# A change to a kernel

A Trainium2 kernel in raw Bass. Each change is traced through the code before it is run; then its result is given, and at the end why.

## The inputs

From the reference program:

~~~python
kernel_name = 'mk_adaln_attn_ffn_d2_seqx_r8_00ec2e'
~~~

The reference program's inputs, by name, type and shape:

~~~text
x: float32 [4, 256, 256]
fside_BxSxS_0: float32 [4, 256, 256]
cond_512: float32 [4, 64]
L0_cond_w: float32 [256]
L0_cond_u: float32 [256]
L0_attn_Wq: float32 [256, 256]
L0_attn_bq: float32 [256]
L0_attn_Wk: float32 [256, 256]
L0_attn_bk: float32 [256]
L0_attn_Wv: float32 [256, 256]
L0_attn_bv: float32 [256]
L0_attn_Wo: float32 [256, 256]
L0_attn_bo: float32 [256]
L0_cond2_w: float32 [256]
L0_cond2_u: float32 [256]
L0_ffn_W1: float32 [1024, 256]
L0_ffn_b1: float32 [1024]
L0_ffn_W2: float32 [256, 1024]
L0_ffn_b2: float32 [256]
L1_cond_w: float32 [256]
L1_cond_u: float32 [256]
L1_attn_Wq: float32 [256, 256]
L1_attn_Wk: float32 [256, 256]
L1_attn_Wv: float32 [256, 256]
L1_attn_Wb: float32 [256, 16]
L1_attn_bb: float32 [16]
L1_attn_Wo: float32 [256, 256]
L1_cond2_w: float32 [256]
L1_cond2_u: float32 [256]
L1_ffn_wg: float32 [256, 8]
L1_ffn_fc1_w: float32 [8, 256, 1024]
L1_ffn_fc1_b: float32 [8, 1024]
L1_ffn_fc2_w: float32 [8, 1024, 256]
L1_ffn_fc2_b: float32 [8, 256]
~~~

## The kernel

This version passes the check below. Parts that the changes do not touch are left out, as marked.

~~~python
from contextlib import ExitStack
import numpy as np
import concourse.bass as bass
from concourse import mybir
F32 = mybir.dt.float32
F32R = mybir.dt.float32r
BF16 = mybir.dt.bfloat16
I32 = mybir.dt.int32
ALU = mybir.AluOpType
ACT = mybir.ActivationFunctionType
AX = mybir.AxisListType
P = 128
B, T, D = 4, 256, 256
N = B * T
CT = D // P
H = 16
HD = D // H
HALF = HD // 2
QT = T // P
VW = HD + 1
NW = 2
NV = 3
GH = 4
NG = H // GH
GHS = (4, 2)
NGS = tuple(H // g for g in GHS)
HID = 1024
MT = HID // P
E = 8
CAP = 2 * N // E
TD = 64
NT = N // P
BLK = 32
NB = P // BLK
NS = T // BLK
HQ = 4
Q4 = H // HQ
QP = Q4 // 2
KG = 5
KP = 4
NK = 3
VB = Q4 * HD + Q4
RUNS_Q = ((0, 1), (0, 2), (1, 3), (0, 1))
RUNS_K = ((0, 2), (0, 2), (0, 1), (2, 3))
SROWS = sum(hi - lo for lo, hi in RUNS_Q) * HD
MROWS = SROWS + 2
MASKED = -1e30
NO_KEY = 1e20
TWO_BF16_ONES = float(np.array([0x3F803F80], np.uint32).view(np.float32)[0])
EXP30 = float(np.exp(np.float32(30.0)))
ROUND = 12582912.0
QMAX = 7.0
THRESHOLD = 0.05
SCORE_SCALE = 1.0 / HD ** 0.5
PRODUCTS = ((0, 0), (0, 1), (1, 0))
RINGS = {
    ("proj", 0): ("big", ("act", "dve")), ("proj", 1): ("mid", ("dve",)), ("vproj", None): ("mid", ("act", "dve")),
    ("scores", 0): ("big", ("dve",)), ("scores", 1): ("mid", ("dve",)),
    ("probs", 0): ("big", ("act",)), ("probs", 1): ("mid", ("act",)),
    ("kscores", None): ("mid", ("act",)), ("kdiag", None): ("mid", ("act",)), ("kprobs", None): ("mid", ("act",)),
    ("pv", 0): ("big", ("act",)), ("pv", 1): ("mid", ("act",)),
    ("otr", 0): ("big", ("dve",)), ("otr", 1): ("mid", ("dve",)),
    ("oT", 0): ("big", ("act",)), ("oT", 1): ("mid", ("act",)),
    ("wo", 0): ("big", ("dve",)), ("wo", 1): ("mid", ("dve",)),
    ("fc1", None): ("big", ("act",)), ("fc2", None): ("big", ("act",)),
    ("ytok", None): ("big", ("act",)), ("xtok", None): ("big", ("dve",)), ("dispT", None): ("small", ("dve",)),
    ("up", None): ("big", ("dve",)), ("down", None): ("small", ("dve",)),
    ("max", None): ("small", ("act",)), ("kmax", None): ("small", ("act",)),
    ("solve", None): ("small", ("dve",)),
    ("route", None): ("small", ("dve",)), ("rank", None): ("small", ("dve",)),
}
BANKS = {"big": ((0, 1, 2), (3, 4, 5)), "mid": ((0, 1), (2, 3)), "small": ((6,), (7,))}
def ring_of(step):
    if (step[0], None) in RINGS:
        return RINGS[step[0], None]
    return RINGS.get((step[0], step[1] if len(step) > 1 else None))
def group_blocks(g):
    return {0: (7,), 1: (0, 6), 2: (1, 5), 3: (2, 4), 4: (3,)}[g]
def later_blocks(g):
    return {0: (0,), 1: (1, 6), 2: (2, 5), 3: (3, 4)}[g]
def spread(chain, ahead):
    o = []
    for i, unit in enumerate(chain):
        o += [unit] + ahead[i * len(ahead) // len(chain):(i + 1) * len(ahead) // len(chain)]
    return o
def first_layer():
    units = [(0, 2), (1, 0), (0, 3), (1, 1), (2, 0), (2, 1), (1, 2), (3, 0), (2, 2), (1, 3), (3, 1), (2, 3), (3, 2), (3, 3)]
    stream = [("wkv", *units[0])]
    for i, unit in enumerate(units):
        stream += [("wkv", *units[i + 1])] if i + 1 < len(units) else []
        stream += [("back", *unit), ("weigh", *unit)]
    stream = iter(stream)
    order, vector = [], []
    def both(*steps):
        order.extend(steps)
        vector.extend(steps)
    def others(*steps):
        order.extend(steps)
    def vec(*steps):
        vector.extend(steps)
    def recur(n=1):
        for _ in range(n):
            step = next(stream)
            both(step)
            if step[0] == "wkv":
                both(("scale", *step[1:]))
    both(("keys", 0), ("values", 0), ("wkv", 0, 0), ("scale", 0, 0), ("keys", 1), ("back", 0, 0), ("weigh", 0, 0), ("gate", 0, 0))
    others(("proj", 0, 0))
    both(("values", 1), ("wkv", 0, 1), ("scale", 0, 1), ("back", 0, 1))
    vec(("proj", 0, 0))
    both(("split", 0, 0), ("weigh", 0, 1), ("gate", 0, 1))
    others(("proj", 0, 1))
    both(("keys", 2), ("keys", 3), ("values", 2))
    recur(1)
    vec(("proj", 0, 1))
    both(("values", 3), ("largest", 0), ("split", 0, 1), ("scores", 0, 0, 0), ("largest", 1), ("scores", 0, 0, 1))
    recur(2)
    both(("scores", 0, 0, 2), ("limit", 0), ("scores", 0, 0, 3), ("minus", 0, 0), ("max", 0, 0))
    recur(1)
    both(("ternary", 0), ("limit", 1))
    recur(1)
    both(("ternary", 1))
    for b in range(B):
        nxt, third, last = b + 1 < B, b + 2 < B, b - 1
        both(("probs", 0, b, 0))
        if nxt:
            both(("scores", 0, b + 1, 0))
        if b:
            both(("oT", 0, last))
        recur()
        both(("probs", 0, b, 1))
        if nxt:
            both(("scores", 0, b + 1, 1))
        if b:
            others(("wo", 0, last))
        recur()
        if b:
            vec(("wo", 0, last))
            both(("gate", 1, last))
        both(("probs", 0, b, 2))
        if nxt:
            both(("scores", 0, b + 1, 2))
        if third:
            both(("gate", 0, b + 2))
        recur()
        both(("probs", 0, b, 3))
        if nxt:
            both(("scores", 0, b + 1, 3), ("minus", 0, b + 1))
        if third:
            others(("proj", 0, b + 2))
        recur()
        if b:
            others(("fc1", last, 0), ("fc1", last, 1))
        if nxt:
            others(("max", 0, b + 1))
        if b == 0:
            both(("alpha", 0), ("alpha", 1))
        recur()
        if third:
            vec(("proj", 0, b + 2))
        both(("pv", 0, b))
        recur()
        if third:
            both(("split", 0, b + 2))
        if b:
            others(("fc2", last))
        others(("otr", 0, b))
        recur()
        if b:
            vec(("fc2", last))
        vec(("otr", 0, b))
        recur()
    last = B - 1
    both(("oT", 0, last))
    recur()
    both(("wo", 0, last), ("gate", 1, last))
    others(("fc1", last, 0), ("fc1", last, 1), ("fc2", last))
    for step in stream:
        both(step)
        if step[0] == "wkv":
            both(("scale", *step[1:]))
    vec(("fc2", last))
    both(("quant",))
    return order, vector
def make_order():
    def groups(kind, layer, b):
        n = {"kscores": KG, "kprobs": KP}.get(kind, NGS[layer])
        return [(kind, layer, b, j) for j in range(n)]
    o = first_layer()[0]
    def keys_then_queries(b):
        return [("proj", 1, b, 1), ("split", 1, b, 1), ("proj", 1, b, 0), ("split", 1, b, 0)]
    o += [("requant", 0), ("gate", 2, 0)] + keys_then_queries(0) + [("qload", 0), ("vproj", 0), ("requant", 1), ("gate", 2, 1)]
    o += keys_then_queries(1) + [("qload", 1), ("vproj", 1), ("requant", 2), ("requant", 3), ("gate", 2, 2)]
    o += groups("kscores", 1, 0) + [("kmax", 1, 0)] + groups("scores", 1, 0)[:4] + [("kdiag", 0), ("den", 0), ("blocks", 0)]
    o += groups("kprobs", 1, 0) + groups("scores", 1, 0)[4:] + [("minus", 1, 0), ("max", 1, 0)]
    o += groups("kscores", 1, 1) + [("kmax", 1, 1)] + keys_then_queries(2)
    o += groups("probs", 1, 0) + [("qload", 2), ("kdiag", 1)] + groups("kprobs", 1, 1) + [("vproj", 2)]
    def one_each(steps):
        return [[step] for step in steps]
    def queries(b):
        return one_each(groups("scores", 1, b)) + [[("minus", 1, b), ("max", 1, b)]]
    def out(b):
        return [[("oT", 1, b)], [("wo", 1, b), ("gate", 3, b)]]
    p1, p2, p3 = (one_each(groups("probs", 1, b)) for b in range(1, B))
    ahead = [queries(1) + one_each(groups("kscores", 1, 2)) + [[("kmax", 1, 2)], [("gate", 2, 3)], [("proj", 1, 3, 1), ("split", 1, 3, 1)],
                                                             [("proj", 1, 3, 0), ("split", 1, 3, 0)], [("vproj", 3)], [("kdiag", 2)]],
             [[("otr", 1, 0)]] + p1[:3] + [[("oT", 1, 0)]] + p1[3:6] + out(0)[1:] + p1[6:] + [[("qload", 3)]]
             + one_each(groups("kscores", 1, 3)) + [[("kmax", 1, 3)]] + queries(2)[:4] + [[("kdiag", 3)]] + queries(2)[4:],
             [[("otr", 1, 1)]] + p2[:3] + [[("oT", 1, 1)]] + p2[3:6] + out(1)[1:] + p2[6:] + queries(3),
             [[("otr", 1, 2)]] + p3[:3] + [[("oT", 1, 2)]] + p3[3:6] + out(2)[1:] + p3[6:]]
    for b in range(B):
        solve = [[("inverse", b)] + ([("den", b + 1), ("blocks", b + 1)] if b + 1 < B else []) + [("solve", b, 0, 0), ("solve", b, 0, 1)]]
# ... lines 213 to 215 left out
        if b + 2 < B:
            o += groups("kprobs", 1, b + 2)[:3]
        o += [("pv", 1, b)]
        if b + 2 < B:
            o += groups("kprobs", 1, b + 2)[3:]
    o += [("otr", 1, B - 1)] + sum(out(B - 1), [])
    o += [("route",)] + [("ytok", i) for i in range(B)] + [("choice", 0), ("rank", 0), ("choice", 1), ("rank", 1)]
    o += [("xtok", i) for i in range(B)]
# ... lines 224 to 231 left out
ORDER = make_order()
def lag(order):
    o, held, solving = [], [], False
    for step in order:
        chain = step[0] in ("inverse", "update", "solve", "den", "blocks")
        if step[0] == "inverse":
            solving = True
        if solving and not chain:
            if step[0:2] == ("gate", 2):
                o.append(step)
                continue
            if step[0] == "minus" or step[0] == "kscores" and step[3] == KG - 1:
                o += held + [step]
                held = []
                continue
            if ring_of(step) and any(ring_of(h) for h in held):
                o += held
                held = []
            held.append(step)
            continue
        o.append(step)
        if step[0] == "solve" and step[2] == NS - 1 or not solving:
            solving = solving and step[-1] == 0
        if step[0] in ("update", "solve") and step[-1] == 1 or not solving:
            o += held
            held = []
    return o + held
DVE_ORDER = lag(first_layer()[1] + ORDER[len(first_layer()[0]):])
assert all([s for s in DVE_ORDER if s[0] == k] == [s for s in ORDER if s[0] == k]
           for k in ("wkv", "weigh", "gate", "minus", "otr", "wo", "proj", "split", "scores"))
def count_rings():
    seen = {r: 0 for r in BANKS}
    freed = {(r, s, e): 0 for r in BANKS for s in range(2) for e in ("act", "dve")}
    last = {}
    out = {}
    for step in ORDER:
        use = ring_of(step)
        if use is None:
            continue
        ring, engines = use
        n = seen[ring]
        slot = n % 2
        before = {}
        for bank in BANKS[ring][slot]:
            before.update(last.get(bank, {}))
        seen[ring] += 1
        after = {}
        for e in engines:
            freed[ring, slot, e] += 1
            after[e] = freed[ring, slot, e]
        for bank in BANKS[ring][slot]:
            last[bank] = {(ring, slot, e): after[e] for e in engines}
        out[step] = (ring, slot, n, before, after)
    return out
USE = count_rings()
NUMBER = {}
for _step in ORDER:
    NUMBER[_step] = sum(1 for s in NUMBER if s[0] == _step[0])
CONSTS = {"ident": P, "tri": P, "ones": P, "cos": T, "sin": CT * T, "masks": 4 * P, "rev": E,
          "trash": 2 * NT}
CONST_W = sum(CONSTS.values())
CONST_AT = {}
# ... lines 294 to 297 left out
COLS = {"w": 4 * CT, "u": 4 * CT, "bq": CT, "bk": CT, "bo": CT, "b1": MT, "b2": CT, "fb1": E * MT}
COL_W = sum(COLS.values())
COL_AT = {}
# ... lines 301 to 304 left out
PARTS_W = 2 * 2 * (CT * HID + MT * D + MT * CAP + CT * CAP)
def program(nc, d):
    with ExitStack() as ctx:
        def sem(name):
            return ctx.enter_context(nc.semaphore(name))
        words = (nc.sbuf_usable_end - nc.sbuf_base) // 4 - 16
        with nc.sbuf_tensor("arena", [P, words], F32) as arena:
            pass
        ctx.enter_context(nc.sbuf_tensor("below_parts", [P, words - PARTS_W], F32))
        psum = ctx.enter_context(nc.psum_tensor("psum", [P, 8, 512], F32))
        top = [0]
        def take(n, at=None):
            if at is None:
                at, top[0] = top[0], top[0] + n
                assert top[0] <= words, (top[0], words)
            return arena[:, at:at + n]
        def v3(ap, a):
            return ap.rearrange("p (a b) -> p a b", a=a)
# ... lines 323 to 329 left out
        QK, KQ, QK_STRICT, KQ_STRICT = range(4)
        tf = take(4 * B)
        dec = take(4 * CT * B)
        back = take(4 * CT * B)
        bvb = take(D)
        bbb = take(Q4)
        small = take(80)
        xT = v3(take(CT * N), CT)
        G = [v3(take(CT * N), CT) for _ in range(2)]
        wq, wk, wo = (v3(take(CT * D), CT) for _ in range(3))
        wvb_flat = take(CT * HQ * VB)
        wv = v3(wvb_flat[:, 0:CT * D], CT)
        wvb = wvb_flat.rearrange("p (c q n) -> p c q n", c=CT, q=HQ)
        wgate = v3(wvb_flat[:, 0:CT * E], CT)
        th = v3(take(CT * T), CT)
        cond = v3(th[:, 0, :], B)
        r1 = top[0]
        stack = {}
        for name in ("q", "k", "kq"):
            for par in (1, 0) if name == "kq" else (0, 1):
                stack[name, par] = take(H * T // 2).bitcast(BF16).rearrange("p (h t) -> p h t", h=H)
        part = take(2 * 3 * CT * T // 2).bitcast(BF16).rearrange("p (o a c) -> p o a c", o=2, a=3)
        qf = v3(take(2 * CT * T), 2)
        vflat = [take(QT * H * VW + 32 - VW) for _ in range(NV)]
        uflat = take(QT * H * VW + 32 - VW)
        vaug = [f[:, 0:QT * H * VW].rearrange("p (t h e) -> p t h e", t=QT, h=H) for f in vflat]
        uaug = uflat[:, 0:QT * H * VW].rearrange("p (t h e) -> p t h e", t=QT, h=H)
        vz = [f[:, 0:NS * Q4 * HD].rearrange("p (s q e) -> p s q e", s=NS, q=Q4) for f in vflat]
        prob = take(H * (T + P)).rearrange("p (h t) -> p h t", h=H)
        otok = v3(take(QT * D), QT)
        oT = v3(take(CT * T), CT)
        mnegs = {k: take(QT * H) for k in ("max", "kmax")}
        mparts = {k: take(QT * H).bitcast(BF16) for k in ("max", "kmax")}
        mT = [take(P // 2).bitcast(BF16) for _ in range(2)]
        rec = take(QT * H)
        r2 = top[0]
        fsT, ek, ekv = (v3(take(CT * N), CT) for _ in range(3))
        scans = [[v3(take(CT * T), CT) for _ in range(4)] for _ in range(2)]
        euks = [v3(take(CT * T), CT) for _ in range(2)]
        w1 = v3(take(CT * HID), CT)
        w2 = v3(take(MT * D), MT)
        e_end = top[0]
        top[0] = r2
        later = [[take(Q4 * (T - (s + 1) * BLK)).rearrange("p (q i) -> p q i", q=Q4) for s in range(NS - 1)]
                 for _ in range(2)]
        ublk = take(NS * Q4 * BLK).rearrange("p (s q e) -> p s q e", s=NS, q=Q4)
        diag = take(BLK * BLK)
        blkA = take(BLK * BLK)
        blkX = take(BLK * BLK)
        blkT = take(BLK * BLK // 4)
        invT = [take(BLK * BLK) for _ in range(2)]
        cT = take(BLK)
        beta = [take(NS * Q4) for _ in range(2)]
# ... lines 383 to 389 left out
        def oraw(layer, b):
            return v3(oraw0 if layer == 0 else invT[b % 2], 4)
        top_all = top[0]
        top[0] = r1
        fcw = [(v3(take(CT * HID), CT), v3(take(MT * D), MT)) for _ in range(NW)]
        b2b = v3(G[0].rearrange("p a b -> p (a b)"), E)
        ytok_flat = take(NT * D)
        ytok = v3(ytok_flat, NT)
        xtok = v3(take(NT * D), NT)
        dtok = [v3(ytok_flat[:, i * 2 * D:(i + 1) * 2 * D], 2) for i in range(2)]
        eo = [v3(ytok_flat[:, i * 2 * D:(i + 1) * 2 * D], 2) for i in range(2, 4)]
        got = [v3(fcw[0][i].rearrange("p a b -> p (a b)"), NT) for i in range(2)]
        outt = v3(fcw[1][0].rearrange("p a b -> p (a b)"), NT)
        rt = take(24 * NT * E)
        idx = take(4 * NT).bitcast(I32)
        assert top[0] <= words - PARTS_W, (top[0], words, PARTS_W, r1)
        top[0] = max(top[0], top_all)
        def parts_of(name, rows, n):
            return [[ctx.enter_context(nc.sbuf_tensor(f"{name}_{which}_parts{i}", [P, rows, n], F32R))
                     for which in ("first", "second")] for i in range(2)]
        w_parts = [parts_of("fc1", CT, HID), parts_of("fc2", MT, D)]
        h_parts = parts_of("hidden", MT, CAP)
        d_parts = parts_of("input", CT, CAP)
        rows_order = [s for s in ORDER if s[0] in ("max", "kmax")]
        tern_flat = take(CT * HID, at=r1 + 4 * (H * T // 2))
        oraw0 = take(QT * H * 32, at=r1 + 5 * (H * T // 2))
        zero = oraw0[:, 0:D]
        hid = v3(tern_flat, MT)
        ffn = [v3(f[:, 0:CT * T], CT) for f in (take(CT * T, at=r1 + 5 * (H * T // 2) + QT * H * 32), vflat[1], vflat[2],
                                                otok.rearrange("p t c -> p (t c)"))]
        def tern_tmp(i):
            return v3(tern_flat, (CT, MT)[i])
        def tern_part(i, k):
            return small[:, 8 + 3 * i + k:9 + 3 * i + k]
        def limit(i, k):
            return small[:, 24 + 2 * i + k:25 + 2 * i + k]
        def x_count(g, b):
            return (g - 1) * B + b + 1
        def stack_of(name, layer, b):
            return b % (NK if layer and name == "k" else 2)
        def stack_count(name, layer, b):
            loads = [(l, i) for l in range(layer + 1) for i in range(B) if (l, i) <= (layer, b) and (l or name != "kq")
                     and stack_of(name, l, i) == stack_of(name, layer, b)]
            return 16 * len(RUNS_Q) * len(loads)
        def row_count(name, layer, b):
            n = b // 2 + 1
            if layer and name == "q":
                n += B // 2
            return 16 * n * (1 if name == "q" else HQ)
        R = {}
        rt_at = [0]
        def ra(n):
            rt_at[0] += n
            return rt[:, rt_at[0] - n:rt_at[0]]
        for k in ("logit", "exp", "score", "score2", "t1"):
            R[k] = ra(NT * E)
        for k in ("oh", "pre"):
            R[k] = [ra(NT * E) for _ in range(2)]
        for k in ("mx", "sum", "rec"):
            R[k] = ra(NT)
        for k in ("m", "key", "gate", "pos", "valid", "slot", "tmp", "base"):
            R[k] = [ra(NT) for _ in range(2)]
        idx_s = [idx[:, s * NT:(s + 1) * NT] for s in range(2)]
        idx_g = [idx[:, (2 + s) * NT:(3 + s) * NT] for s in range(2)]
        def big(slot, bank):
            return psum[:, 3 * slot + bank, :]
        def wide(slot):
            return psum[:, 3 * slot:3 * slot + 2, :]
        def pair(slot):
            return psum[:, 2 * slot:2 * slot + 2, :]
        def two(layer, slot):
            return pair(slot) if layer else wide(slot)
        def one(layer, slot):
            return two(layer, slot)[:, 0, :]
        def heads_of(layer, slot):
            if layer:
                return (pair(slot)[:, 0, :].rearrange("p (h t) -> p h t", h=GHS[1]),
                        pair(slot)[:, 1, 0:GHS[1] * P].rearrange("p (h t) -> p h t", h=GHS[1]))
            return (wide(slot).rearrange("p a (h t) -> p (a h) t", h=2),
                    big(slot, 2).rearrange("p (h t) -> p h t", h=GH))
        def block_cols(slot, most, n):
            at = 0 if n == most else 2 * most
            return pair(slot)[:, :, at:at + 2 * n].rearrange("p a (q n) -> p a q n", q=QP)
        def score_cols(slot, g, s):
            return block_cols(slot, T - g * BLK, (s + 1) * BLK)
        def later_cols(slot, g, s):
            return block_cols(slot, T - (g + 1) * BLK, T - (s + 1) * BLK)
        def acc(half):
            return psum[:, 4 + half, :].rearrange("p (q i) -> p q i", q=QP)
        def single(slot):
            return psum[:, 6 + slot, :]
# ... lines 481 to 508 left out
        tern_abs = sem("ternary_absolute")
        tern_cnt = sem("ternary_counts")
        tern_lim = sem("ternary_limits")
        tern_above = sem("ternary_excess_sums")
# ... lines 513 to 539 left out
        HALVES = [slice(i * H // 2, (i + 1) * H // 2) for i in range(2)]
        def bt(b):
            return slice(b * T, (b + 1) * T)
        def wait_done(eng, step, by):
            ring, slot, n, before, after = USE[step]
            eng.wait_ge(freed[ring, slot, by], after[by])
        def wait_pe(eng, step):
            eng.wait_ge(written[USE[step][0]], USE[step][2] + 1)
        Z_PER_B = 2 * (NS - 1)
        def z_count(b, s, half):
            return Z_PER_B * b + 2 * (s - 1) + half + 1
        def upd_count(b, s, half):
            return Z_PER_B * b + 2 * s + half + 1
        @block.sync
        def _(sp):
# ... lines 555 to 560 left out
            for w_, n_ in ((wq, "wq0"), (wk, "wk0"), (wv, "wv0"), (wo, "wo0")):
                sp.dma_start(w_, d[n_]).then_inc(loaded["att0"], 16)
            sp.dma_start(bvb, d["bv"].rearrange("(o c) -> o c", o=1).to_broadcast([P, D])).then_inc(loaded["att0"], 16)
            for hh in range(HQ):
# ... lines 565 to 571 left out
            def load_expert(e):
                for i in range(2):
                    if e >= NW:
                        sp.wait_ge(w_second[i], e - NW + 1)
                    sp.dma_start(fcw[e % NW][i], d[("fc1", "fc2")[i]][e]).then_inc(w_loaded[e % NW], 16)
            def load_dispatched(e):
                if e >= 2:
                    wait_pe(sp, ("dispT", e - 2))
                sp.dma_start(dtok[e % 2], d["disp"][e * CAP:(e + 1) * CAP, :].rearrange("(s p) c -> p s c", p=P)
                             ).then_inc(dtok_loaded[e % 2], 16)
            def load_stack(name, layer, b, i, runs):
                at = stack_of(name, layer, b)
                rows = d["parts"][layer * B + b, i].rearrange("a c (e h) t -> (a c e) h t", h=H)
                r = 0
                for lo, hi in runs:
                    sp.dma_start(stack[name, at][r:r + (hi - lo) * HD, :, :], rows[lo * HD:hi * HD, :, :]
                                 ).then_inc(stacked[name, at], 16)
                    r += (hi - lo) * HD
            for step in ORDER:
# ... lines 591 to 639 left out
                elif kind == "solve" and step[3] == 1:
# ... lines 641 to 644 left out
                    if b and s == 0:
                        wait_pe(sp, ("pv", 1, b - 1))
                    for hh in range(HQ):
                        sp.dma_start(uaug[r * BLK:(r + 1) * BLK, t, hh * Q4:(hh + 1) * Q4, 0:HD], ublk[hh * BLK:(hh + 1) * BLK, s, :, 0:HD]
                                     ).then_inc(u_moved, 16)
                elif kind == "route":
                    sp.wait_ge(gated, NUMBER["gate", 3, B - 1] + 1)
                    for e in range(NW):
                        load_expert(e)
# ... lines 654 to 676 left out
        def _(pe):
            def acquire(step):
                ring, slot, n, before, after = USE[step]
                for key in before:
                    pe.wait_ge(freed[key], before[key])
                return slot
            def mm(out, lhsT, rhs, start=True, stop=True):
                return nc.tensor.matmul(out, lhsT, rhs, start=start, stop=stop)
            def wrote(step, ins):
                ins.then_inc(written[USE[step][0]], 1)
            count = {}
            for step in ORDER:
# ... lines 689 to 691 left out
                if kind == "proj":
                    layer, b = step[1:3]
                    g = 0 if layer == 0 else 2
                    pe.wait_ge(gated, NUMBER["gate", g, b] + 1)
                    if b == 0:
                        pe.wait_ge(loaded[f"att{layer}"], 16 * (5 if layer == 0 else 3))
# ... lines 698 to 824 left out
                elif kind == "pv":
                    _, layer, b = step
                    wait_done(pe, ("probs", layer, b, NGS[layer] - 1), "act")
                    if layer == 0:
                        wait_done(pe, ("proj", 0, b), "dve")
                        val = vflat[b % NV]
                    else:
# ... lines 832 to 840 left out
                elif kind == "otr":
                    _, layer, b = step
                    wait_done(pe, ("pv", layer, b), "act")
                    slot = acquire(step)
                    raw = oraw(layer, b)
# ... lines 846 to 850 left out
                elif kind == "oT":
                    _, layer, b = step
                    wait_done(pe, ("otr", layer, b), "dve")
                    slot = acquire(step)
                    out = v3(one(layer, slot), CT)
# ... lines 856 to 870 left out
                elif kind == "fc1":
                    _, b, half = step
                    if i == 0:
                        pe.wait_ge(tern_ready, 2)
                    pe.wait_ge(gated, NUMBER["gate", 1, b] + 1)
                    slot = acquire(step)
                    out = wide(slot).rearrange("p a (m t) -> p (a m) t", m=2)
# ... lines 878 to 923 left out
                elif kind == "route":
                    pe.wait_ge(gated, NUMBER["gate", 3, B - 1] + 1)
                    slot = acquire(step)
                    wg = wgate
# ... lines 928 to 990 left out
        def _(act):
            own = [0]
            def step_(ins):
                own[0] += 1
                ins.then_inc(act_own, 1)
            def settle():
                act.wait_ge(act_own, own[0])
            def filled(step):
                wait_pe(act, step)
                return USE[step][1]
            def give_back(step, ins):
                ins.then_inc(freed[USE[step][0], USE[step][1], "act"], 1)
            A = nc.scalar.activation
            act.wait_ge(exps_ready, 1)
            A(tf[:, B:2 * B], tf[:, 0:B], ACT.Exp, scale=-1.0).then_inc(ek_ready, 1)
            act.wait_ge(loaded["columns"], 16)
            A(small[:, 0:4 * CT], col["w"], ACT.Exp).then_inc(ek_ready, 1)
            for step in ORDER:
# ... lines 1009 to 1038 left out
                elif kind == "gate":
# ... lines 1040 to 1045 left out
                    if n:
                        act.wait_ge(gated, n)
                    A(th, xT[:, :, bt(b)], ACT.Tanh, scale=0.5).then_inc(tanh_ready, 1)
                elif kind == "proj" and step[1] == 0:
                    _, layer, b = step
# ... lines 1051 to 1066 left out
                elif kind == "vproj":
                    b = step[1]
                    slot = filled(step)
                    if b < NV:
                        wait_pe(act, ("pv", 0, B - 1))
                    give_back(step, A(vz[b].rearrange("p (a s) q e -> p a s (q e)", a=2),
                                      pair(slot)[:, :, 0:NB * VB].rearrange("p a (s n) -> p a s n", s=NB)[:, :, :, 0:Q4 * HD],
# ... lines 1074 to 1083 left out
                elif kind == "probs":
                    _, layer, b, j = step
                    slot = filled(step)
                    if b or layer:
                        pl, pb = (layer, b - 1) if b else (0, B - 1)
                        wait_pe(act, ("pv", pl, pb))
                    hs = slice(j * GHS[layer], (j + 1) * GHS[layer])
                    scale = 1.0 if layer else SCORE_SCALE
                    hi, lo = heads_of(layer, slot)
                    step_(A(prob[:, hs, 0:T], hi, ACT.Exp, scale=scale))
                    give_back(step, A(prob[:, hs, T:T + P], lo, ACT.Exp, scale=scale))
                elif kind == "kdiag":
                    b = step[1]
# ... lines 1097 to 1099 left out
                    else:
                        act.wait_ge(gate_ready, NUMBER["weigh", 3, B - 1] + 1)
                    give_back(step, A(diag, pair(slot).rearrange("p a n -> p (a n)"), ACT.Exp))
                elif kind == "kprobs":
                    _, layer, b, g = step
                    slot = filled(step)
                    if g == 0 and b >= 2:
                        act.wait_ge(acc_written, upd_count(b - 2, NS - 2, 1))
                    for s in later_blocks(g):
# ... lines 1109 to 1113 left out
                elif kind == "kscores":
# ... lines 1115 to 1117 left out
                    for s in group_blocks(g):
                        cols_ = score_cols(slot, g, s)
                        for q in range(Q4):
                            n = s * Q4 + q
                            s_ = cols_[:, q // QP, q % QP, :]
                            ins = A(s_, s_, ACT.Exp, bias=nbias[:, n:n + 1], accum_out=ncc[b][:, n:n + 1])
                    give_back(step, ins)
                elif kind == "pv":
                    _, layer, b = step
                    slot = filled(step)
                    n = NUMBER[step]
                    if layer == 0:
                        if b:
                            wait_pe(act, ("otr", 0, b - 1))
                        else:
                            act.wait_ge(disp_zero, 16)
                    else:
                        wait_pe(act, ("solve", b, NS - 1, 1))
                        act.wait_ge(invT_ready, b + 1)
                    give_back(step, A(oraw(layer, b), two(layer, slot).rearrange("p a (g t) -> p (a g) t", g=2), ACT.Copy))
                elif kind == "oT":
                    slot = filled(step)
                    n = NUMBER[step]
                    if n:
                        prev = [s for s in ORDER if s[0] == "wo"][n - 1]
                        wait_pe(act, prev)
                    give_back(step, A(oT, v3(one(step[1], slot), CT), ACT.Copy))
                elif kind == "limit":
                    i = step[1]
                    w_ = (w1, w2)[i]
                    act.wait_ge(tern_lim, i + 1)
                    if i:
                        act.wait_ge(tern_abs, i)
                    for k, sign in enumerate((1.0, -1.0)):
                        A(tern_tmp(i), w_, ACT.Relu, bias=limit(i, 1), scale=sign, accum_out=tern_part(i, k)).then_inc(tern_above, 1)
                        act.wait_ge(tern_above, 2 * i + k + 1)
                elif kind == "ternary":
                    i = step[1]
                    act.wait_ge(tern_cnt, i + 1)
                    A(tern_tmp(i), (w1, w2)[i], ACT.Square, accum_out=tern_part(i, 2)).then_inc(tern_abs, 1)
                elif kind == "fc1":
                    _, b, half = step
                    slot = filled(step)
                    if half == 0:
                        if b:
                            wait_pe(act, ("fc2", b - 1))
                        else:
                            act.wait_ge(tern_ready, 2)
                            act.wait_ge(tern_abs, 2)
                    out = wide(slot).rearrange("p a (m t) -> p (a m) t", m=2)
                    for mm_ in range(MT // 2):
                        m = half * (MT // 2) + mm_
                        ins = A(hid[:, m, :], out[:, mm_, :], ACT.Gelu, bias=col["b1"][:, m:m + 1], scale=small[:, 56:57])
                        if mm_ < MT // 2 - 1:
                            step_(ins)
                        else:
                            give_back(step, ins)
                elif kind == "fc2":
                    b = step[1]
                    slot = filled(step)
                    if b:
                        wait_pe(act, ("pv", 0, b) if b < B - 1 else ("oT", 0, b))
                    for c in range(CT):
                        ins = A(ffn[b][:, c, :], big(slot, 0)[:, c * T:(c + 1) * T], ACT.Identity,
                                bias=col["b2"][:, c:c + 1], scale=small[:, 57:58])
                        if c < CT - 1:
                            step_(ins)
# ... lines 1185 to 1189 left out
                elif kind == "ytok":
                    n = step[1]
                    slot = filled(step)
                    give_back(step, A(ytok[:, 2 * n:2 * n + 2, :], v3(big(slot, 0), 2), ACT.Copy))
                elif kind == "up":
                    _, e, half = step
                    slot = filled(step)
                    out = wide(slot).rearrange("p a (m t) -> p (a m) t", m=2)
                    for mm_ in range(MT // 2):
                        m = half * (MT // 2) + mm_
                        ins = A(out[:, mm_, :], out[:, mm_, :], ACT.Gelu,
                                bias=col["fb1"][:, e * MT + m:e * MT + m + 1])
                        if mm_ < MT // 2 - 1:
                            step_(ins)
                        else:
# ... lines 1205 to 1213 left out
        def _(dve):
            V = nc.vector
            own = [0]
            def st(ins):
                own[0] += 1
                ins.then_inc(dve_own, 1)
            def settle():
                dve.wait_ge(dve_own, own[0])
            def link(ins):
                st(ins)
                settle()
            def filled(step):
                wait_pe(dve, step)
                return USE[step][1]
            def give_back(step, ins):
                ins.then_inc(freed[USE[step][0], USE[step][1], "dve"], 1)
            def after_give_back(step):
                wait_done(dve, step, "dve")
            def r3(name, s=None):
                return v3(R[name] if s is None else R[name][s], NT)
            def e8(ap):
                return ap.unsqueeze(2).to_broadcast([P, NT, E])
# ... lines 1236 to 1251 left out
            for step in DVE_ORDER:
# ... lines 1253 to 1284 left out
                elif kind == "weigh":
# ... lines 1286 to 1298 left out
                    if c == 2:
                        wait_pe(dve, ("proj", 0, b))
                    elif c == 3:
                        wait_pe(dve, ("fc1", b, 1))
# ... lines 1303 to 1313 left out
                elif kind == "proj":
                    layer, b = step[1:3]
                    slot = filled(step)
                    if layer == 0:
                        if b == 0:
                            dve.wait_ge(aug_ready, NV + 1)
                        if b >= NV:
                            wait_pe(dve, ("pv", 0, b - NV))
                        give_back(step, V.tensor_tensor(
                            vaug[b % NV][:, :, :, 0:HD], big(slot, 2).rearrange("p (t h e) -> p t h e", t=QT, h=H),
# ... lines 1324 to 1332 left out
                elif kind == "split":
# ... lines 1334 to 1340 left out
                    else:
                        of, o = (1, 0), slice(0, 2)
                        wait_done(dve, ("proj", layer, b), "act")
                    link(V.tensor_tensor(qf[:, o], qf[:, o], part[:, o, 0], ALU.subtract))
                    link(V.tensor_copy(part[:, o, 1], qf[:, o]))
# ... lines 1346 to 1371 left out
                elif kind == "scores":
# ... lines 1373 to 1378 left out
                    give_back(step, V.tensor_reduce(mneg[:, j * n:(j + 1) * n], lo, axis=AX.X, op=ALU.max, negate=True))
                elif kind == "minus":
                    _, layer, b = step
                    n = NUMBER[step]
                    mneg, mpart = mnegs["max"], mparts["max"]
                    after_give_back(("scores", layer, b, NGS[layer] - 1))
                    settle()
                    link(V.tensor_scalar_min(mneg, mneg, NO_KEY))
                    if n:
                        wait_pe(dve, [s for s in ORDER if s[0] == "max"][n - 1])
                    hi, lo = (mpart[:, i * QT * H:(i + 1) * QT * H].rearrange("p (h t) -> p t h", t=QT)
                              for i in range(2))
                    link(V.tensor_copy(hi, v3(mneg, QT)))
                    V.tensor_tensor(lo, v3(mneg, QT), hi, ALU.subtract).then_inc(mparts_ready["max"], 1)
                elif kind == "otr":
                    _, layer, b = step
                    n = NUMBER[step]
                    slot = filled(step)
                    o_ = two(layer, slot).rearrange("p t (h e) -> p t h e", h=H)
                    if n:
                        prev = [s for s in ORDER if s[0] == "oT"][n - 1]
                        wait_pe(dve, prev)
                    r_ = v3(rec, QT)
                    link(V.reciprocal(r_, o_[:, :, :, HD]))
                    give_back(step, V.tensor_tensor(otok.rearrange("p t (h e) -> p t h e", h=H), o_[:, :, :, 0:HD],
                                                    r_.unsqueeze(3).to_broadcast([P, QT, H, HD]), ALU.mult))
                elif kind == "wo":
                    _, layer, b = step
                    slot = filled(step)
# ... lines 1408 to 1416 left out
                            else:
                                give_back(step, ins)
                    else:
                        give_back(step, V.tensor_tensor(y, src, y, ALU.add))
                    after_give_back(step)
                    V.nop().then_inc(x_ready, 1)
                elif kind == "largest":
                    i = step[1]
                    if i == 0:
                        dve.wait_ge(loaded["tern"], 32)
                    V.tensor_reduce(small[:, 32 + i:33 + i], (w1, w2)[i], axis=AX.XY, op=ALU.max,
                                    apply_absolute_value=True).then_inc(tern_in, 1)
                elif kind == "limit":
                    i = step[1]
                    dve.wait_ge(tern_max, i + 1)
                    st(V.tensor_scalar(limit(i, 0), small[:, 34 + i:35 + i], THRESHOLD, None, ALU.mult))
                    V.tensor_scalar(limit(i, 1), small[:, 34 + i:35 + i], -THRESHOLD, None, ALU.mult).then_inc(tern_lim, 1)
                    dve.wait_ge(tern_lim, i + 1)
                elif kind == "ternary":
                    i = step[1]
                    w_ = (w1, w2)[i]
                    tmp = tern_tmp(i)
                    settle()
                    dve.wait_ge(tern_above, 2 * (i + 1))
                    link(V.tensor_scalar(tmp, w_, limit(i, 1), None, ALU.is_lt))
                    V.scalar_tensor_tensor(out=w_, in0=w_, scalar=limit(i, 0), in1=tmp, op0=ALU.is_gt, op1=ALU.subtract
                                           ).then_inc(tern_cnt, 1)
                elif kind == "alpha":
                    i = step[1]
                    s_ = small
                    dve.wait_ge(tern_sum, i + 1)
                    sums = s_[:, 16 + 3 * i:19 + 3 * i]
                    st(V.tensor_scalar_max(s_[:, 48:49], sums[:, 2:3], 1.0))
                    link(V.tensor_tensor(s_[:, 50:51], sums[:, 0:1], sums[:, 1:2], ALU.add))
                    st(V.reciprocal(s_[:, 49:50], s_[:, 48:49]))
                    link(V.scalar_tensor_tensor(out=s_[:, 51:52], in0=sums[:, 2:3], scalar=limit(i, 0), in1=s_[:, 50:51],
                                                op0=ALU.mult, op1=ALU.add))
                    V.tensor_tensor(s_[:, 56 + i:57 + i], s_[:, 51:52], s_[:, 49:50], ALU.mult).then_inc(tern_ready, 1)
                    dve.wait_ge(tern_ready, i + 1)
                elif kind == "fc2":
                    b = step[1]
                    wait_done(dve, step, "act")
                    st(V.tensor_reduce(small[:, 60 + b:61 + b], ffn[b], axis=AX.XY, op=ALU.max, apply_absolute_value=True))
                elif kind == "quant":
                    settle()
                    V.tensor_reduce(small[:, 64:65], small[:, 60:64], axis=AX.X, op=ALU.max).then_inc(amax_in, 1)
                    dve.wait_ge(amax_out, 1)
                    link(V.tensor_scalar(small[:, 66:67], small[:, 65:66], 1.0 / QMAX, 1e-8, ALU.mult, ALU.add))
                    link(V.reciprocal(small[:, 67:68], small[:, 66:67]))
# ... lines 1466 to 1505 left out
                elif kind == "inverse":
                    b = step[1]
                    dve.wait_ge(inv_ready, b + 1)
                    if b >= 2:
                        wait_pe(dve, ("otr", 1, b - 2))
                    V.transpose(invT[b % 2].rearrange("p (n i) -> p i n", i=BLK),
                                blkX.rearrange("p (i j) -> p i j", i=BLK)).then_inc(invT_ready, 1)
# ... lines 1513 to 1585 left out
                            link(V.tensor_tensor(R["gate"][i], R["m"][i], R["tmp"][1], ALU.mult))
                            st(V.tensor_tensor(R["gate"][i], R["gate"][i], R["valid"][i], ALU.mult))
# ... lines 1588 to 1592 left out
                        link(V.tensor_tensor(gap, R["gate"][1], R["gate"][0], ALU.subtract))
# ... lines 1594 to 1596 left out
                        st(V.tensor_tensor(R["gate"][0], R["gate"][0], gap, ALU.add))
                        link(V.tensor_tensor(R["gate"][1], R["gate"][1], gap, ALU.subtract))
# ... lines 1599 to 1640 left out
                    ins = V.scalar_tensor_tensor(out=outt[:, t, :], in0=got[i][:, t, :], scalar=R["gate"][i][:, t:t + 1],
                                                 in1=outt[:, t, :] if i else xtok[:, t, :], op0=ALU.mult, op1=ALU.add)
# ... lines 1643 to 1647 left out
        def _(pool):
            own = [0]
            def link(ins):
                own[0] += 1
                ins.then_inc(pool_own, 1)
                pool.wait_ge(pool_own, own[0])
            RED = bass.bass_isa.ReduceOp
            G_ = nc.gpsimd
            def ones_rows(par):
                two = stack["k", par][SROWS:MROWS, :, :].rearrange("p h t -> p (h t)").bitcast(F32)
                G_.memset(two, TWO_BF16_ONES).then_inc(ones_ready, 1)
                pool.wait_ge(ones_ready, par + 1)
# ... lines 1660 to 1665 left out
            for step in ORDER:
# ... lines 1667 to 1673 left out
                elif kind == "ternary":
                    i = step[1]
                    pool.wait_ge(tern_above, 2 * (i + 1))
                    pool.wait_ge(tern_abs, i + 1)
                    G_.partition_all_reduce(small[:, 16 + 3 * i:19 + 3 * i], small[:, 8 + 3 * i:11 + 3 * i], P, RED.add
                                            ).then_inc(tern_sum, 1)
# ... lines 1680 to 1684 left out
                elif kind == "qload" and step[1] == 0:
                    pool.wait_ge(parts_ready[0], B + 1)
                    wait_done(pool, ("fc2", B - 1), "act")
                    pool.wait_ge(gate_ready, NUMBER["weigh", 3, B - 1] + 1)
                    ones_rows(2)
                    G_.memset(ublk, 0.0).then_inc(pad_ready, 1)
                elif kind == "wo" and step[1] == 0 and step[2] == B - 1:
                    wait_pe(pool, step)
                    for w_, n_ in ((wq, "wq1"), (wk, "wk1"), (wo, "wo1")):
                        G_.dma_start(w_, d[n_]).then_inc(loaded["att1"], 16)
                elif kind == "route":
                    wait_pe(pool, ("vproj", B - 1))
# ... lines 1697 to 1747 left out
def _tables():
# ... lines 1749 to 1760 left out
    out["rev"] = np.tile(E - np.arange(E), (P, 1))
    out["trash"] = E * CAP + np.arange(2 * NT)[None, :] * P + p[:, None]
    return np.concatenate([np.asarray(out[k], np.float32) for k in CONSTS], axis=1)
def _rows(a):
    return np.ascontiguousarray(a.reshape(-1, P, a.shape[-1]).transpose(1, 0, 2))
def _col(a):
    return a.reshape(-1, P).T
def kernel(**inputs):
# ... lines 1769 to 1789 left out
    for name, arr in arrays.items():
        arrays[name] = np.ascontiguousarray(arr)
        d[name] = nc.dram_tensor(name, arr.shape, mybir.dt.from_np(arr.dtype), kind="ExternalInput").ap()
    d["parts"] = nc.dram_tensor("parts", (2 * B, 2, 3, CT, P, T), BF16, kind="Internal").ap()
    d["disp"] = nc.dram_tensor("dispatched", (E * CAP + 2 * N, D), F32, kind="Internal").ap()
    d["eo"] = nc.dram_tensor("expert_rows", (E * CAP, D), F32, kind="Internal").ap()
    d["out"] = nc.dram_tensor("out", (N, D), F32, kind="ExternalOutput").ap()
# ... lines 1797 to 1800 left out
~~~

## The check

Each version is built for the chip and then run in the instruction-level simulator with its race detector on. The run must end, and the outputs must be finite and agree with the reference within bounds. A version can fail by a data race, a semaphore race, a deadlock, NaN or inf, wrong values, a read of memory that it has not written, or a refusal by the build. The simulator fills memory that was never written with NaN and refuses most reads of bytes that still belong to an earlier tile.

## Change 1, to the kernel above

~~~diff
--- before.py
+++ after.py
@@ -105,23 +105,24 @@
             if step[0] == "wkv":
                 both(("scale", *step[1:]))
     both(("keys", 0), ("values", 0), ("wkv", 0, 0), ("scale", 0, 0), ("keys", 1), ("back", 0, 0), ("weigh", 0, 0), ("gate", 0, 0))
+    both(("values", 1), ("wkv", 0, 1), ("scale", 0, 1), ("back", 0, 1))
     others(("proj", 0, 0))
-    both(("values", 1), ("wkv", 0, 1), ("scale", 0, 1), ("back", 0, 1))
     vec(("proj", 0, 0))
-    both(("split", 0, 0), ("weigh", 0, 1), ("gate", 0, 1))
+    both(("largest", 0), ("split", 0, 0), ("weigh", 0, 1), ("gate", 0, 1), ("keys", 2), ("keys", 3), ("values", 2))
+    recur(1)
     others(("proj", 0, 1))
-    both(("keys", 2), ("keys", 3), ("values", 2))
+    both(("values", 3), ("largest", 1))
+    vec(("proj", 0, 1))
+    both(("scores", 0, 0, 0), ("limit", 0), ("limit", 1))
     recur(1)
-    vec(("proj", 0, 1))
-    both(("values", 3), ("largest", 0), ("split", 0, 1), ("scores", 0, 0, 0), ("largest", 1), ("scores", 0, 0, 1))
-    recur(2)
-    both(("scores", 0, 0, 2), ("limit", 0), ("scores", 0, 0, 3), ("minus", 0, 0), ("max", 0, 0))
+    both(("scores", 0, 0, 1), ("split", 0, 1), ("scores", 0, 0, 2))
     recur(1)
-    both(("ternary", 0), ("limit", 1))
+    both(("scores", 0, 0, 3), ("minus", 0, 0), ("max", 0, 0), ("ternary", 0))
     recur(1)
-    both(("ternary", 1))
     for b in range(B):
         nxt, third, last = b + 1 < B, b + 2 < B, b - 1
+        if third:
+            both(("gate", 0, b + 2))
         both(("probs", 0, b, 0))
         if nxt:
             both(("scores", 0, b + 1, 0))
@@ -131,37 +132,37 @@
         both(("probs", 0, b, 1))
         if nxt:
             both(("scores", 0, b + 1, 1))
+        if third:
+            others(("proj", 0, b + 2))
         if b:
             others(("wo", 0, last))
         recur()
+        if third:
+            vec(("proj", 0, b + 2))
         if b:
             vec(("wo", 0, last))
             both(("gate", 1, last))
+        else:
+            both(("ternary", 1))
         both(("probs", 0, b, 2))
         if nxt:
             both(("scores", 0, b + 1, 2))
-        if third:
-            both(("gate", 0, b + 2))
         recur()
         both(("probs", 0, b, 3))
         if nxt:
             both(("scores", 0, b + 1, 3), ("minus", 0, b + 1))
-        if third:
-            others(("proj", 0, b + 2))
-        recur()
         if b:
             others(("fc1", last, 0), ("fc1", last, 1))
         if nxt:
             others(("max", 0, b + 1))
+        if third:
+            both(("split", 0, b + 2))
+        recur()
+        recur()
+        both(("pv", 0, b))
         if b == 0:
             both(("alpha", 0), ("alpha", 1))
         recur()
-        if third:
-            vec(("proj", 0, b + 2))
-        both(("pv", 0, b))
-        recur()
-        if third:
-            both(("split", 0, b + 2))
         if b:
             others(("fc2", last))
         others(("otr", 0, b))
@@ -169,10 +170,11 @@
         if b:
             vec(("fc2", last))
         vec(("otr", 0, b))
-        recur()
+        if b < B - 1:
+            recur()
     last = B - 1
     both(("oT", 0, last))
-    recur()
+    recur(2)
     both(("wo", 0, last), ("gate", 1, last))
     others(("fc1", last, 0), ("fc1", last, 1), ("fc2", last))
     for step in stream:
@@ -258,7 +260,9 @@
     return o + held
 DVE_ORDER = lag(first_layer()[1] + ORDER[len(first_layer()[0]):])
 assert all([s for s in DVE_ORDER if s[0] == k] == [s for s in ORDER if s[0] == k]
-           for k in ("wkv", "weigh", "gate", "minus", "otr", "wo", "proj", "split", "scores"))
+           for k in ("wkv", "weigh", "gate", "minus", "split"))
+assert [s for s in DVE_ORDER if ring_of(s) and ring_of(s)[0] == "big" and "dve" in ring_of(s)[1]] == \
+    [s for s in ORDER if ring_of(s) and ring_of(s)[0] == "big" and "dve" in ring_of(s)[1]]
 def count_rings():
     seen = {r: 0 for r in BANKS}
     freed = {(r, s, e): 0 for r in BANKS for s in range(2) for e in ("act", "dve")}
~~~

### Trace

1. Hunks, in the order of the diff.
 - Hunk 1a (prologue): `("values", 1)`, `("wkv", 0, 1)`, `("scale", 0, 1)` and `("back", 0, 1)` move before `others(("proj", 0, 0))`. Touches the ACT order.
 - Hunk 1b: `largest` 0 and 1 come earlier, and `limit` 0 and `limit` 1 become neighbours after `scores` 0,0,0. `ternary` 0 now follows `max` 0,0, and `ternary` 1 leaves the prologue. Touches `small`, `tern_flat`, `w1`, `w2`, `tern_lim`, `tern_abs`, `tern_above` and `tern_cnt`.
 - Hunk 1c: `split` 0,1 moves between scores groups, and the prologue's recur count goes from 5 to 4.
 - Hunk 1d (loop): `gate` 0,b+2 goes to the top, `proj` 0,b+2 after `probs` 1, `split` 0,b+2 before `pv`, `alpha` after `pv`, and `ternary` 1 into b = 0.
 - Hunk 1e (tail): the last trip drops one recur, and the tail does `recur(2)`.
 - Hunk 2: the order assertion is narrowed, and one on big-ring DVE steps is added.

2. Stream supply. `units` has 14 entries, so the stream holds 14 wkv, 14 back and 14 weigh, 42 items. Recurs: 4 in the prologue, 8 per trip for b = 0..2, 7 for b = 3, then 2: 4 + 24 + 7 + 2 = 37. `next(stream)` never runs dry, and the closing loop takes the last 5.

3. Does the earlier `gate` 0,b+2 precede its data? The stream begins wkv(0,2), wkv(1,0), back(0,2), weigh(0,2), so weigh(0,2) is item 4. Four recurs precede b = 0, so gate 0,2 comes just after it. At b = 1, 12 items are consumed and weigh(0,3) is item 10. For gate 1: weigh(1,0) is item 7 of 14, weigh(1,1) item 13 of 22, weigh(1,2) item 22 of 30, weigh(1,3) item 31 of 37. All hold.

4. Can a DVE `weigh` wait on PE work placed later? `wait_pe(dve, ("proj", 0, b))` for c == 2: weigh(2,0) is item 16, weigh(2,1) 19, weigh(2,2) 28, weigh(2,3) 37; proj 0,2 is issued in b = 0 and proj 0,3 in b = 1, both ahead. `wait_pe(dve, ("fc1", b, 1))` for c == 3: weigh(3,0) is item 25, and fc1(0,1) comes after 15 items; weigh(3,1) is item 34, fc1(1,1) after 23. Items 40 and 42 run in the closing loop, after fc1(2,1) and fc1(3,1). No cycle there.

5. Do the assertions refuse the build? In the prologue, nothing with a big-ring DVE use lies between `others(("proj", 0, 0))` and its `vec`, nor between those for proj 0,1. In the loop PE order is proj(b+2), wo(last), and the vec order is proj, then wo, with only recur steps between. otr follows likewise. `keys`, `values` and `wkv` are not in `RINGS`. gate, minus, split, wkv and weigh are all placed by `both`. The printed part gives no refusal.

6. Ternary chain, old order: limit 0, ternary 0, limit 1, ternary 1. New order: `both(("scores", 0, 0, 0), ("limit", 0), ("limit", 1))`, then one scores-and-split line, then the line that ends in `("max", 0, 0), ("ternary", 0)`. ACT walks `for step in ORDER:`, so its queue has limit 0, limit 1, ternary 0.
 Does ACT limit 1 need anything that ternary 0 gives? The branch reads `act.wait_ge(tern_lim, i + 1)` and then `if i:` / `act.wait_ge(tern_abs, i)`. At i = 0 it waits for `tern_lim` >= 1 and makes `tern_above` 1, then 2. At i = 1 it waits for `tern_lim` >= 2, which DVE can supply: DVE limit 1 waits only for `tern_max` 2. Then it waits for `tern_abs` >= 1.

7. Who increments `tern_abs`? ACT's ternary: `A(tern_tmp(i), (w1, w2)[i], ACT.Square, accum_out=tern_part(i, 2)).then_inc(tern_abs, 1)`. At i = 0 that gives the first increment. The other printed uses are waits: ACT fc1 `act.wait_ge(tern_abs, 2)` and Pool `pool.wait_ge(tern_abs, i + 1)`. Two ternary steps and a final threshold of 2 agree with exactly these two increments, so no third source fits the counts. Some lines are left out and are not guessed at.
 ACT's stream is in order, and the Trainium skill's PSUM page calls the ScalarE queue strict FIFO. ACT limit 1 therefore waits for an increment of an instruction behind it in its own queue. `tern_abs` stays 0 and the wait never ends.

8. Consequences. DVE runs limit 1 and ternary 0 as far as its waits allow: `dve.wait_ge(tern_above, 2)` is met by ACT limit 0, and `tern_cnt` reaches 1. ACT never reaches its ternary 0, so Pool's `tern_abs` >= 1 wait also stalls. ACT's `max` and `probs` stop, so ring slots with ACT owners are never freed, and PE and DVE follow.

9. Other places. `alpha` after `pv` still precedes fc1 in b = 1, so `pe.wait_ge(tern_ready, 2)` has a producer. proj 0,3 on DVE waits for `pv` 0,0, issued in b = 0, ahead of b = 1. `split` 0,b+2 before `pv` touches `qf` and `part`; its stack loads are partly left out. `ternary` 1 in b = 0 would be after limit 1, as required.

10. Weighing. The ACT self-wait is certain on every schedule: limit 1 waits for `tern_abs` >= 1 while the only visible producer stands behind it. No earlier race or refusal shows up in the printed lines. The forecast is a hang, reached early in the first layer.

Verdict before the run: it deadlocks (chance of passing: 3 in 100).

### Result

The version deadlocked.

~~~text
DeadlockException: Deadlock detected!
simulate(): machine quiescent with 11 timeline(s) still parked — deadlock:
  Core 0: ACT waits for an instruction of its own.
  Core 0: ACT is stuck at I-6950 (Activation, kernel.py:1156): ternary_absolute (Sem163) is 0 and must be >= 1. ACT I-6965 (Activation, kernel.py:1161) would add 1, but comes 10 instructions after this wait, on the same engine; 1 more instruction would add to it.
  Core 0: DVE is stuck at I-8025 (TensorScalarPtr, kernel.py:1315): tanh_ready (Sem140) is 2 and must be >= 3. ACT I-6967 (Activation, kernel.py:1052) would add 1, but comes 11 instructions after I-6950, where ACT is stuck; 13 more instructions would add to it.
  Core 0: SP is stuck at I-100 (DMACopy, kernel.py:634): small_slot0_freed_by_act (Sem122) is 0 and must be >= 1. ACT I-6963 (Activation, kernel.py:1087) would add 1, but comes 9 instructions after I-6950, where ACT is stuck; 5 more instructions would add to it.
  Core 0: PL is stuck at I-9962 (PartitionAllReduce, kernel.py:1682): ternary_absolute (Sem163) is 0 and must be >= 1. ACT I-6965 (Activation, kernel.py:1161) would add 1, but comes 10 instructions afte
~~~

## Trying a fix

Steps 6 and 7 found it: ACT I-6950, `limit` 1, waits for `ternary_absolute` >= 1 ahead of I-6965, its sole first producer. That wait guards `tern_flat`. The limits can stay neighbouring with DVE `ternary` 0 behind all four `tern_above` counts, and DVE `ternary` 1 behind ACT's first Square.

~~~diff
--- before.py
+++ after.py
@@ -1151,6 +1151,4 @@
                     w_ = (w1, w2)[i]
                     act.wait_ge(tern_lim, i + 1)
-                    if i:
-                        act.wait_ge(tern_abs, i)
                     for k, sign in enumerate((1.0, -1.0)):
                         A(tern_tmp(i), w_, ACT.Relu, bias=limit(i, 1), scale=sign, accum_out=tern_part(i, k)).then_inc(tern_above, 1)
@@ -1442,5 +1440,7 @@
                     tmp = tern_tmp(i)
                     settle()
-                    dve.wait_ge(tern_above, 2 * (i + 1))
+                    dve.wait_ge(tern_above, 4)
+                    if i:
+                        dve.wait_ge(tern_abs, i)
                     link(V.tensor_scalar(tmp, w_, limit(i, 1), None, ALU.is_lt))
                     V.scalar_tensor_tensor(out=w_, in0=w_, scalar=limit(i, 0), in1=tmp, op0=ALU.is_gt, op1=ALU.subtract
~~~

Both ACT limits now finish before DVE writes `tern_flat`; `ternary` 1 on DVE follows the first Square, and `tern_cnt` 2 holds back the second. ACT's `tern_above` waits order the two limits. All producers stand earlier in their queues, so no new cycle appears. The second increments of `tern_abs` and `tern_cnt` follow the waits on the first. The main risk is a fault in the left-out lines around the earlier `proj`, `split` and `gate` steps. Chance of passing: 82 in 100.

The patched version passed the check.

The pass confirms that the moved waits end the deadlock and that the printed hunks of change 1 hold the order this check tests; the patched version was not run on a chip. The patch cures the fault and keeps the two limits neighbouring. It gives up the overlap of DVE's `ternary` 0 with ACT's `limit` 1, which the shared `tern_flat` rules out. The patch's note that the second increments follow the waits on the first is too wide for Pool: no printed line puts ACT's second Square after Pool's wait for `tern_abs` >= 1. That increment is safe because it comes after the first one, through DVE's wait on `tern_abs` and ACT's wait for `tern_cnt` 2.

## Why change 1 failed

The rule is that an engine cannot be released by its own later instruction. The code and the message show it. By the Trainium skill's account of unsatisfiable waits, a chip would hang too (not run).

The same wait stood in the passing kernel. There `ternary` 0 preceded `limit` 1, so the wait was met, and it ordered the Relu writes of `tern_tmp(1)` after the Square.

The trace in hindsight. Steps 6 and 7 decided it.

Step 8 is right that ACT leaves ring slots unfreed: SP waits on `small_slot0_freed_by_act`, which is 0. It is false that DVE stops because of those slots: DVE had passed `ternary` 0 and stopped on `tanh_ready` 2 of 3, which `gate` 0,2 on ACT would raise. The message as printed does not show PE. Step 6's "waits only for `tern_max` 2" omits `dve.wait_ge(tern_lim, i + 1)` in the same branch, which DVE meets itself.

Step 9 checks `ternary` 1 only against `limit` 1. It leaves out that DVE's write of `tern_flat` there also has to follow ACT's first Square, and that the neighbouring limits put ACT's second pair of Relus beside DVE's `ternary` 0 in that buffer.

The recounts hold: 42 stream items, 37 recurs, 5 left. The first result settles the Pool stall and that the build's assertions passed. Step 5's assertion claim and step 9's `split` remark leaned on left-out lines. The first run never reached the later places; the patched version ran through them and passed.

To carry over. When a change reorders steps that one in-order engine walks, check each wait of that engine against the position of the increment it needs, and if it is that engine's own, see that it comes earlier. Before removing such a wait, find which buffer reuse it guarded, here `tern_flat`, and order that reuse another way.
